# A change to a kernel

A Trainium2 kernel in raw Bass for eight cores. Each change is traced through the code before it is run; then its result is given, and at the end why.

## The inputs

From the reference program:

~~~python
kernel_name = 'mk_decoder_preln_d2_seqx_r8_25a1ff'
~~~

The reference program's inputs, by name, type and shape, before any split over the cores:

~~~text
x: float32 [16, 256, 128]
ctx_1024: float32 [16, 64, 128]
itok_BxSx64_0_2047: int32 [16, 256, 64]
mask_Bx1xSxS2_fk1: float32 [16, 1, 256, 64]
L0_attn_Wkv: float32 [128, 2048]
L0_attn_bkv: float32 [2048]
L0_attn_Wq: float32 [128, 1024]
L0_attn_bq: float32 [1024]
L0_attn_Wp: float32 [1024, 128]
L0_attn_bp: float32 [128]
L0_xattn_W_q: float32 [128, 128]
L0_xattn_W_kv_down: float32 [128, 128]
L0_xattn_W_kv_up: float32 [256, 128]
L0_xattn_W_out: float32 [128, 128]
L0_ffn_ln_scale: float32 [128]
L0_ffn_ln_bias: float32 [128]
L0_ffn_gate_w: float32 [8, 128]
L0_ffn_Wg: float32 [8, 128, 256]
L0_ffn_Wu: float32 [8, 128, 256]
L0_ffn_Wd: float32 [8, 256, 128]
L0_ffn_sWg: float32 [128, 256]
L0_ffn_sWu: float32 [128, 256]
L0_ffn_sWd: float32 [256, 128]
L1_attn_f_in_w: float32 [644, 128]
L1_attn_f_conv_w: float32 [384, 4]
L1_attn_f_conv_b: float32 [384]
L1_attn_f_dt_bias: float32 [4]
L1_attn_f_A_log: float32 [4]
L1_attn_f_Dp: float32 [4]
L1_attn_f_norm_w: float32 [256]
L1_attn_f_out_w: float32 [128, 256]
L1_attn_b_in_w: float32 [644, 128]
L1_attn_b_conv_w: float32 [384, 4]
L1_attn_b_conv_b: float32 [384]
L1_attn_b_dt_bias: float32 [4]
L1_attn_b_A_log: float32 [4]
L1_attn_b_Dp: float32 [4]
L1_attn_b_norm_w: float32 [256]
L1_attn_b_out_w: float32 [128, 256]
L1_xattn_W_q: float32 [128, 1024]
L1_xattn_W_k: float32 [128, 1024]
L1_xattn_W_v: float32 [128, 1024]
L1_xattn_W_o: float32 [1024, 128]
L1_ffn_gate_w: float32 [128, 8]
L1_ffn_gate_b: float32 [8]
L1_ffn_expert_w: float32 [8, 128, 128]
L1_ffn_expert_b: float32 [8, 128]
~~~

## The kernel

This version passes the check below. Parts that the changes do not touch are left out, as marked.

~~~python
from contextlib import ExitStack
import concourse.bass as bass
from concourse import mybir
F32 = mybir.dt.float32
F32R = mybir.dt.float32r
I32 = mybir.dt.int32
BF16 = mybir.dt.bfloat16
ALU = mybir.AluOpType
ACT = mybir.ActivationFunctionType
AX = mybir.AxisListType.X
LN_EXP = "natural_log_exp_and_others"
NCORES = 8
P = 128
BALL, S, D = 16, 256, 128
B = BALL // NCORES
U = S // P
NT = B * U
TOK = NT * P
K = 64
EPS = 1e-5
class Scope:
    def __init__(self, nc, stack, prefix, sems):
        self.nc, self.stack, self.prefix, self.sems = nc, stack, prefix, sems
    def sb(self, name, shape, dt=F32):
        return self.stack.enter_context(self.nc.sbuf_tensor(f"{self.prefix}_{name}", shape, dt))
    def ps(self, name, shape, dt=F32):
        return self.stack.enter_context(self.nc.psum_tensor(f"{self.prefix}_{name}", shape, dt))
    def sem(self, name):
        self.sems.append(self.nc.alloc_semaphore(f"{self.prefix}_{name}"))
        return self.sems[-1]
def bcast(ap, n, where):
    return ap.unsqueeze(where).to_broadcast(list(ap.shape[:where]) + [n] + list(ap.shape[where:]))
def product(pe, out, lhsT, rhs):
    for n, (a, b) in enumerate(((0, 1), (1, 0), (0, 0))):
        mm = pe.matmul(out, lhsT(a), rhs(b), start=(n == 0), stop=(n == 2))
    return mm
def keep_busy(pe, out, operand, n):
    for _ in range(n):
        pe.matmul(out, operand, operand, start=True, stop=True)
# ... lines 40 to 46 left out
class Norm:
    def __init__(self, m, name, n, sems):
        self.n, self.sems = n, sems
# ... lines 50 to 53 left out
        self.base = sems.n_counted
# ... lines 55 to 59 left out
    def finish(self, dve):
        dve.wait_ge(self.sems.counted, self.base + self.n)
        for t in range(self.n):
            dve.bn_aggr(self.mv[:, t, :], self.stats[:, t, :]).then_inc(self.sems.counted, 1)
# ... lines 64 to 74 left out
class Weights:
# ... lines 76 to 85 left out
    def wait(self, eng, group):
        eng.wait_ge(self.loaded[group], 16 * len(self.groups[group]))
class CounterBuffers:
    PACK, BITS = 3, 7
    GROUPS = -(-K // PACK)
    BATCH = GROUPS // 2
# ... lines 92 to 103 left out
def row_counter(b, m, w, bias):
    NEVER = -1e30
    PACK, BITS, GROUPS, BATCH = b.PACK, b.BITS, b.GROUPS, b.BATCH
# ... lines 107 to 145 left out
    def unpack(dve):
        base = 11 + 2 * (BATCH + 1)
# ... lines 148 to 167 left out
class ExpertHalves:
    def __init__(self, keep, w):
        self.raw = [w["ge_wg"], w["ge_wu"]]
        _, self.experts, f = w.dram["ge_wg"].shape
# ... lines 172 to 174 left out
        self.xnT = keep.sb("rows_normed_T", [D, TOK])
# ... lines 176 to 194 left out
    def normalise(self, dve, norm, x, u):
        norm.ready(dve)
        for b in range(B):
            norm.tile(dve, self.xn[:, B * u + b, :], x[:, B * u + b, :], b).then_inc(self.xn_ready, 1)
    def turn(self, pe, ident, bank, u):
        pe.wait_ge(self.xn_ready, B * u + B)
        for b in range(B):
            mm = pe.transpose(bank[:, P * b : P * b + P], self.xn[:, B * u + b, :], ident[:, :])
        mm.then_inc(self.xn_turned, 1)
    def copy_turned(self, act, bank, u):
        some = slice(B * P * u, B * P * u + B * P)
# ... lines 206 to 208 left out
    def split(self, dve, u):
        some = slice(B * P * u, B * P * u + B * P)
# ... lines 211 to 213 left out
    def copy_high(self, act, i):
        n, some = self.parts[i]
        act.activation(self.halves[n][:, 0, some, :], self.raw[n][:, some, :], ACT.Copy).then_inc(self.high, 1)
    def subtract(self, dve, i):
        n, some = self.parts[i]
        dve.wait_ge(self.high, i + 1)
        dve.tensor_tensor(self.halves[n][:, 1, some, :], self.raw[n][:, some, :], self.halves[n][:, 0, some, :], ALU.subtract).then_inc(self.low, 1)
class CrossContext:
    H, HD = 16, 64
    HP = H // 2
# ... lines 224 to 227 left out
        self.valued = keep.sb("valued", [P, B, self.HP, D])
        self.mask_halves = keep.sb("mask_halves", [P, 2, NT, K], F32R)
        self.ident = keep.sb("ident_rounded", [P, P], F32R)
    def begin(self, m, banks):
        self.blocks = {n: m.sb(f"{n}_blocks", [P, B, self.HP, 2, K]) for n in ("key", "value")}
        self.banks = banks
# ... lines 234 to 244 left out
        pool.tensor_copy(self.ident[:, :], self.w["ident"][:, :]).then_inc(self.mask_low, 1)
    def project(self, pe, which):
# ... lines 247 to 250 left out
        weight = self.w["xa_wk" if which == "key" else "xa_wv"]
# ... lines 252 to 256 left out
    def copy_blocks(self, act, which, half):
        act.wait_ge(self.project_mm, (2 if which == "value" else 0) + half + 1)
        for e in range(2):
            src = self.banks[half].rearrange("p (c b k) -> p c b k", c=4, b=B)
            act.activation(self.blocks[which][:, :, 4 * half : 4 * half + 4, e, :].rearrange("p b c k -> p c b k"), src,
                           ACT.Identity, scale=self.w["ga_pmask"][:, e : e + 1]).then_inc(self.block_ready, 1)
    def fold(self, pe, j):
# ... lines 264 to 267 left out
        bank = self.banks[j % 2]
# ... lines 269 to 279 left out
    def copy_folded(self, act, j):
        act.wait_ge(self.fold_mm, j + 1)
        bank = self.banks[j % 2]
# ... lines 283 to 289 left out
class SelfBuffers:
    H, HD = 16, 64
    HP, Q = H // 2, B * H
    PP = P // BALL
    NALL = S // PP
    HT = NALL // U
    def __init__(self, nc, sems):
        H, HP, Q, HT, NALL = self.H, self.HP, self.Q, self.HT, self.NALL
# ... lines 298 to 313 left out
            self.xnT = m.sb("xnT", [D, 2, NT * P], F32R)
# ... lines 315 to 320 left out
            self.probsT = m.sb("probsT", [P, U, HT, 2 * Q])
            self.xall = m.sb("x_all", [P, NALL, D])
            self.qk = m.sb("queries", [D, S // 2, B, H, 2])
class GatheredKeys:
    H, HD = 16, 8
    HP, VW = H // 2, 2 * (HD + 1)
# ... lines 327 to 331 left out
def attentions(nc, block, stack, x, ident, w, sems, own_norm, all_norm, ga_norms, next_norms, bias, sa, gathered, halves, cross):
    H, HD, HP, Q, PP, NALL, HT = sa.H, sa.HD, sa.HP, sa.Q, sa.PP, sa.NALL, sa.HT
# ... lines 334 to 338 left out
    xall, xallT, xnT, ah, mh, qk, yT = sa.xall, sa.xallT, sa.xnT, sa.ah, sa.mh, sa.qk, sa.yT
    wqT, wkT, one, idle, ccol, qbias = sa.wqT, sa.wkT, sa.one, sa.idle, sa.ccol, sa.qbias
    spread, probsT, shifted, probs = sa.spread, sa.probsT, sa.shifted, sa.probs
# ... lines 342 to 344 left out
    IN = HT // 2
    banks = m.ps("banks", [P, 8, 512])
# ... lines 347 to 351 left out
    scored, soft, exp_ready, probsT_ready = (m.sem(n) for n in ("scored", "soft", "exp_ready", "probsT_ready"))
    attended, o_copied, projected, x_out = (m.sem(n) for n in ("attended", "o_copied", "projected", "x_out"))
# ... lines 354 to 380 left out
    GH, GD, GP, VW = gathered.H, gathered.HD, gathered.HP, gathered.VW
# ... lines 382 to 386 left out
    glogits = g.sb("logits", [P, GH, K])
# ... lines 388 to 390 left out
    gprobsT = g.sb("probsT", [P, 2, GP, P])
# ... lines 392 to 394 left out
    ps_s = banks[:, 4:6, :].rearrange("p n (h k) -> p (n h) k", k=K)
# ... lines 396 to 405 left out
    gscored, logits_ready, max_ready, shifted_ready = (g.sem(n) for n in ("scored", "logits_ready", "max_ready", "shifted_ready"))
    gexp_ready, probs_turned, gprobsT_ready = (g.sem(n) for n in ("exp_ready", "probs_turned", "probsT_ready"))
    gattended, rinv_ready, o_ready = g.sem("attended"), g.sem("rinv_ready"), g.sem("o_ready")
# ... lines 409 to 443 left out
    def _(pe):
# ... lines 445 to 454 left out
        def fold_queries(half):
            pe.wait_ge(qk_loaded[half], 32)
            for i in range(4):
                for n in (2 * half, 2 * half + 1):
                    h = heads[4 * n + i]
                    r, c = HD * (h % 2), h // 2
                    bank, at = place(h)
# ... lines 462 to 469 left out
        def turn(j):
            n, last = 4 * j // CT, (4 * j + 3) % CT
            pe.wait_ge(xn_ready, OWN_TILES * n + min(OWN_TILES, last + 1))
            if last >= OWN_TILES:
                pe.wait_ge(xn_pool, (CT - OWN_TILES) * n + last + 1 - OWN_TILES)
            if j >= 2:
                pe.wait_ge(xallT_ready, j - 1)
            else:
                pe.wait_ge(qbias_ready, 1)
            for i in range(4):
                mm = pe.transpose(psum_bank[x_bank[j % 2]][:, P * i : P * i + P], xall[:, 4 * j + i, :], ident[:, :])
            mm.then_inc(xn_turned, 1)
# ... lines 482 to 514 left out
        def scores(u, some):
# ... lines 516 to 562 left out
        def attend(u, half, some):
            for i in some:
                if i == 0 and half == 0:
                    pe.wait_ge(probsT_ready, u + 1)
                    if u:
                        pe.wait_ge(o_copied, 7)
                        pe.wait_ge(key_ready, 1)
                        pe.wait_ge(val_ready, 1)
                    else:
                        pe.wait_ge(m_ready, 4)
                if i == 0 and half == 1:
                    pe.wait_ge(o_copied, 8 * u + 1)
                for k in range(4):
                    rows, i_u = slice(2 * BALL * k, 2 * BALL * k + 2 * BALL), IN * half + i
                    mm = pe.matmul(psum_bank[o_banks[u][half][k]][:, 2 * Q * i : 2 * Q * i + 2 * Q], xall[rows, HT * u + i_u, :],
                                   probsT[rows, u, i_u, :], start=True, stop=True)
            if i == IN - 1:
                mm.then_inc(attended, 1)
# ... lines 581 to 626 left out
        def turn_probs(n, half):
            if half == 0:
                pe.wait_ge(gexp_ready, n + 1)
            if n:
                pe.wait_ge(gprobsT_ready, 2 * n + half - 1)
            elif half:
                pe.wait_ge(x_out, NT)
            for c in range(4 * half, 4 * half + 4):
                mm = pe.transpose(ps_p[:, c, :], gprobs[:, n % 2, P * c : P * c + P], ident[:, :])
            mm.then_inc(probs_turned, 1)
# ... lines 637 to 776 left out
        def copy_o(u, half, some=range(4)):
# ... lines 778 to 844 left out
        for half in range(2):
# ... lines 846 to 867 left out
    def _(dve):
# ... lines 869 to 901 left out
        def softmax(u):
            dve.wait_ge(scored, u + 1)
            logits = psum_bank[s_bank[u]].rearrange("p (g t) -> p g t", t=BALL)
# ... lines 905 to 924 left out
        def add(u):
            dve.wait_ge(y_turned, u + 1)
            some = slice(B * u, B * u + B)
# ... lines 928 to 937 left out
        def take_values():
            dve.wait_ge(val_mm, 1)
            dst = vals[:, :, :, :].rearrange("p b c (e w) -> p (b c) e w", e=2)[:, :, :, 0:GD]
            src = ps_v.rearrange("p b (c e d) -> p (b c) e d", e=2, d=GD)
# ... lines 942 to 963 left out
        def gather_add(u):
            dve.wait_ge(gprojected, u + 1)
            some = slice(B * u, B * u + B)
# ... lines 967 to 1004 left out
def gated_experts(nc, block, stack, x, ident, w, sems, norms, next_norms, halves, rows, done):
    E, F, TOP = 8, 256, 2
# ... lines 1007 to 1013 left out
    xnT, xT = halves.xnT, halves.xT
    gt = m.sb("gate", [P, 16, NT, E])
    gs = m.sb("gate_stats", [P, 14, NT])
    weight = m.sb("weight", [P, NT, E])
# ... lines 1018 to 1020 left out
    ps_y = [m.ps(f"ps_y{n}", [P, NT, D]) for n in range(3)]
    ps_l = m.ps("ps_l", [P, 512])
    logits_mm = m.sem("logits_mm")
    gated, gate_root, gate_exp = m.sem("gated"), m.sem("gate_root"), m.sem("gate_exp")
# ... lines 1025 to 1092 left out
    def _(dve):
# ... lines 1094 to 1114 left out
        def choose(n, step):
# ... lines 1116 to 1125 left out
            dve.tensor_tensor(pick, mark, bcast(first, E, 2), ALU.is_equal).then_inc(gated, 1)
# ... lines 1127 to 1130 left out
        def weigh():
# ... lines 1132 to 1135 left out
            dve.tensor_reduce(gs[:, 9, :], g(13), AX, ALU.add).then_inc(gated, 1)
            dve.wait_ge(gated, 24)
            dve.tensor_scalar(gs[:, 10, :], gs[:, 9, :], EPS, None, ALU.add).then_inc(gated, 1)
            dve.wait_ge(gated, 25)
            dve.reciprocal(gs[:, 11, :], gs[:, 10, :]).then_inc(gated, 1)
            dve.wait_ge(gated, 26)
            dve.tensor_tensor(weight[:, :, :], g(13), bcast(gs[:, 11, :], E, 2), ALU.mult).then_inc(gated, 1)
# ... lines 1143 to 1151 left out
        def add(e):
# ... lines 1153 to 1155 left out
            if e == 0:
                dve.tensor_tensor(x[:, :, :], x[:, :, :], ps_y[0][:, :, :], ALU.add).then_inc(added, 1)
            else:
                for t in range(NT):
                    op = dve.scalar_tensor_tensor(x[:, t, :], ps_y[e % 3][:, t, :], weight[:, t, e - 1 : e], x[:, t, :], ALU.mult, ALU.add)
# ... lines 1161 to 1171 left out
        for u in range(U):
            dve.wait_ge(last_mm, u + 1)
            for t in range(B * u, B * u + B):
                dve.scalar_tensor_tensor(x[:, t, :], ps_y[(NE - 1 + u) % 3][:, t, :], weight[:, t, NE - 2 : NE - 1], x[:, t, :],
                                         ALU.mult, ALU.add).then_inc(last_added, 1)
            for t in range(B * u, B * u + B):
                dve.wait_ge(last_added, t + 1)
                next_norms[u].count(dve, x[:, t, :], t % B)
            next_norms[u].finish(dve)
        for u in range(U):
            rows.normalise(dve, next_norms[u], x, range(B * u, B * u + B))
# ... lines 1183 to 1189 stand in the diff
    FAR = -120.0
    m = Scope(nc, stack, "ss", sems)
    dirs = "fb"
    m.sb("rows_kept", [P, 2, NT, D])
    xnT = rows.xnT
    rows.begin(m)
    pad = m.sb("padded", [P, DIRS, CH, B, S + TAPS - 1])
    acc = m.sb("convolved", [P, DIRS, CH, B, S])
    xs = m.sb("xs", [P, DIRS, CH, B, S])
    cs = m.sb("c_rows", [P, DIRS, NT * P])
    sz = m.sb("silu_z", [P, DIRS, NT, INNER])
    xb = m.sb("x_and_b", [P, DIRS, NT, INNER + STATE])
    sc = m.sb("scores", [P, DIRS, NT, P])
    small = m.sb("small", [P, 10, DIRS, NT, HEADS])
    aneg = m.sb("a_neg", [P, DIRS, HEADS])
    ow = m.sb("out_w", [P, DIRS, 2, D])
# ... lines 1206 to 1219 left out
    y_out = m.sb("y_out", [P, DIRS, NT, D])
    ssq = m.sb("sum_squares", [P, DIRS, NT])
    mean = m.sb("mean_square", [P, DIRS, NT])
    ln_mean = m.sb("ln_mean", [P, DIRS, NT])
    rms = m.sb("inverse_rms", [P, DIRS, NT])
    padded = m.sem("padded")
    in_mm, in_ready, z_mm, z_ready, dt_ready = (m.sem(n) for n in ("in_mm", "in_ready", "z_mm", "z_ready", "dt_ready"))
    own_tap, dt_mm = m.sem("own_tap"), m.sem("dt_mm")
    conv, xs_ready, c_mm, c_ready = (m.sem(n) for n in ("conv", "xs_ready", "c_mm", "c_ready"))
    g_mm, g_ready, turned_in, xb_ready = (m.sem(n) for n in ("g_mm", "g_ready", "turned_in", "xb_ready"))
    prep, a_sem, masked_ready, d_mm, ex_ready = (m.sem(n) for n in ("prep", "act_prep", "a_masked_ready", "d_mm", "ex_ready"))
    edge_ready, u_ready, mt_ready, ud_ready = (m.sem(n) for n in ("edge_ready", "u_ready", "mt_ready", "ud_ready"))
    state_mm, state_ready, inter_mm, inter_ready = (m.sem(n) for n in ("state_mm", "state_ready", "inter_mm", "inter_ready"))
    y_mm, y2_ready, y3_ready, xd_ready = (m.sem(n) for n in ("y_mm", "y2_ready", "y3_ready", "xd_ready"))
    sq_ready, turned, yT_ready, out_mm, out_ready = (m.sem(n) for n in ("sq_ready", "turned", "yT_ready", "out_mm", "out_ready"))
    meant, inv, added, summed = m.sem("meant"), m.sem("inverted"), m.sem("added"), m.sem("summed")
    banks = [m.ps(f"ps{n}", [P, 512]) for n in range(8)]
# ... lines 1237 to 1242 stand in the diff
    inclusive = lambda d: w[f"{dirs[d]}_inclusive"]
    conv_w, conv_b = lambda d: w[f"{dirs[d]}_conv_w"], lambda d: w[f"{dirs[d]}_conv_b"]
    dt, a = small[:, 8, :, :, :], small[:, 9, :, :, :]
    def tile(v, q):
        d, b = v // B, v % B
        return d, U * b + (1 - q if d else q)
# ... lines 1249 to 1253 left out
    @block.gpsimd
    def _(pool):
        for d in range(DIRS):
            pool.memset(pad[:, d, :, :, hole(d) : hole(d) + TAPS - 1], 0.0).then_inc(padded, 1)
        w.wait(pool, "ss")
        pool.wait_ge(prep, 9)
        def mask_decays(v, q):
# ... lines 1261 to 1263 left out
            pool.tensor_tensor(an[:, q, :, :], bcast(inclusive(d)[:, :], HEADS, 1), bcast(a[:, d, g, :], P, 2), ALU.mult).then_inc(masked_ready, 1)
        def skip(v, q):
            d, g = tile(v, q)
            if v:
                pool.wait_ge(y2_ready, 2 * v + q - 1)
            pool.wait_ge(xb_ready, NT * d + g + 1)
            view = xb[:, d, g, 0:INNER].rearrange("p (h d) -> p h d", h=HEADS)
            pool.tensor_tensor(xd[:, q, :, :], view, bcast(w["ss_dp"][:, d, :], HEADDIM, 2), ALU.mult).then_inc(xd_ready, 1)
        mask_decays(0, 0)
        mask_decays(0, 1)
        for v in range(NV):
# ... lines 1275 to 1280 left out
    def _(pe):
        w.wait(pe, "ss")
        def project(d):
            win = w[f"{dirs[d]}_in"]
            for c in range(CH):
# ... lines 1286 to 1288 left out
                pe.matmul(ps_in[c][:, :], win[:, INNER + P * c : INNER + P * c + P], xnT[:, :], start=True, stop=True).then_inc(in_mm, 1)
# ... lines 1290 to 1344 left out
        def carry(v, q):
            d, g = tile(v, q)
            if q == 0:
                if v:
                    pe.wait_ge(inter_ready, v)
                pe.wait_ge(ud_ready, v + 1)
                pe.matmul(ps_s[0:STATE, 0:INNER], xb[:, d, g, INNER:], ud[:, :, :], start=True, stop=True).then_inc(state_mm, 1)
            else:
                pe.wait_ge(state_ready, v + 1)
                pe.matmul(ps_s[:, INNER : 2 * INNER], cs[0:STATE, d, P * g : P * g + P], st[:, :], start=True, stop=True).then_inc(inter_mm, 1)
        def turn(v, q):
            n = 2 * v + q
            pe.wait_ge(y3_ready, n + 1)
            if v:
                pe.wait_ge(out_ready, n - 1)
            for c in range(2):
                mm = pe.transpose(ps_t[q][:, P * c : P * c + P], y3[:, q, P * c : P * c + P], ident[:, :])
            mm.then_inc(turned, 1)
        def out(v, q):
            pe.wait_ge(yT_ready, 2 * v + q + 1)
            for c in range(2):
                mm = pe.matmul(ps_t[q][:, INNER : INNER + D], yT[:, q, c, :], ow[:, v // B, c, :], start=(c == 0), stop=(c == 1))
            mm.then_inc(out_mm, 1)
        pe.wait_ge(prep, 9)
        pe.wait_ge(z_ready, 2 * DIRS)
        pe.wait_ge(in_ready, DIRS * CH)
        pe.wait_ge(own_tap, DIRS * CH)
# ... lines 1372 to 1383 left out
        for v in range(NV):
# ... lines 1385 to 1390 left out
            if v:
                turn(v - 1, 1)
            if v < NV - 1:
# ... lines 1394 to 1397 left out
            if v == 0:
                pe.wait_ge(xb_ready, DIRS * NT)
                pe.wait_ge(g_ready, DIRS)
            within(v, 1)
            turn(v, 0)
            if v < NV - 1:
# ... lines 1404 to 1415 stand in the diff
        act.activation(aneg[:, :, :], w["ss_a_log"][:, :, :], ACT.Exp).then_inc(a_sem, 1)
        act.wait_ge(prep, 4)
        act.activation(small[:, 3, :, :, :], small[:, 2, :, :, :], ACT.Exp, scale=-1.0).then_inc(a_sem, 1)
        act.wait_ge(a_sem, 2)
        act.activation(small[:, 4, :, :, :], small[:, 3, :, :, :], ACT.Ln, bias=1.0).then_inc(a_sem, 1)
        act.preload_act_table(ACT.Silu)
        act.wait_ge(padded, DIRS)
        def copy_projections(d):
            for c in range(CH):
                act.wait_ge(in_mm, CH * d + c + 1)
                act.activation(pad[:, d, c, :, first(d) : first(d) + S], ps_in[c][:, :].rearrange("p (b s) -> p b s", b=B), ACT.Copy).then_inc(in_ready, 1)
                act.activation(acc[:, d, c, :, :], ps_in[c][:, :].rearrange("p (b s) -> p b s", b=B), ACT.Identity,
                               scale=conv_w(d)[:, c, TAPS - 1 : TAPS], bias=conv_b(d)[:, c : c + 1]).then_inc(own_tap, 1)
# ... lines 1429 to 1431 left out
        def features(d, c):
            act.wait_ge(conv, (TAPS - 1) * (CH * d + c + 1))
            act.activation(xs[:, d, c, :, :], acc[:, d, c, :, :], ACT.Silu).then_inc(xs_ready, 1)
        def copy_c(d):
            act.wait_ge(c_mm, d + 1)
            act.activation(cs[:, d, :], ps_c[:, :], ACT.Copy).then_inc(c_ready, 1)
        def copy_turned(d, g):
            act.wait_ge(turned_in, NT * d + g + 1)
            act.activation(xb[:, d, g, :], ps_turned[d][g % 2][:, 0 : INNER + STATE], ACT.Copy).then_inc(xb_ready, 1)
# ... lines 1441 to 1453 left out
        def decays(v, q):
# ... lines 1455 to 1458 left out
            act.activation(ex[:, q, :, :], ps_d[q][:, :].rearrange("p (h i) -> p h i", h=HEADS), ACT.Exp).then_inc(ex_ready, 1)
            if v:
                act.wait_ge(ud_ready if q == 0 else inter_ready, v)
            act.activation(eb[:, q, :], ps_e[:, 0:HEADS], ACT.Exp).then_inc(edge_ready, 1)
        def copy_state(v):
# ... lines 1464 to 1466 left out
            act.activation(st[:, :], ps_s[0:STATE, 0:INNER], ACT.Copy).then_inc(state_ready, 1)
# ... lines 1468 to 1471 left out
        def copy_gated(v, q):
# ... lines 1473 to 1476 left out
            act.activation(yT[:, q, :, :], ps_t[q][:, 0:INNER].rearrange("p (c j) -> p c j", c=2), ACT.Copy).then_inc(yT_ready, 1)
        def invert_rms(d, some, n):
            act.wait_ge(meant, n)
            act.activation(ln_mean[:, d, some], mean[:, d, some], ACT.Ln).then_inc(inv, 1)
            act.wait_ge(inv, 2 * n - 1)
            act.activation(rms[:, d, some], ln_mean[:, d, some], ACT.Exp, scale=-0.5).then_inc(inv, 1)
# ... lines 1483 to 1489 stand in the diff
            act.activation(y_out[:, d, g, :], ps_t[q][:, INNER : INNER + D], ACT.Copy).then_inc(out_ready, 1)
        decays(0, 0)
        copy_c(1)
        copy_turned(1, 0)
        copy_turned(1, 1)
        decays(0, 1)
        for v in range(NV - 1):
# ... lines 1497 to 1512 left out
        copy_state(NV - 1)
        square(NV - 2, 1)
        copy_gated(NV - 2, 1)
        invert_rms(*pair(NV - 2), NV - 1)
        square(NV - 1, 0)
        copy_out(NV - 2, 1)
        copy_gated(NV - 1, 0)
        invert_rms(*single(NV - 1, 0), NV)
# ... lines 1521 to 1528 left out
    def _(dve):
        w.wait(dve, "ss")
        def convolve(d):
            for c in range(CH):
                dve.wait_ge(in_ready, CH * d + c + 1)
                dve.wait_ge(own_tap, CH * d + c + 1)
                for n in range(TAPS - 1):
                    at = TAPS - 1 - n if d else n
                    src, dst = pad[:, d, c, :, at : at + S], acc[:, d, c, :, :]
                    if n:
                        dve.wait_ge(conv, (TAPS - 1) * (CH * d + c) + n)
                    dve.scalar_tensor_tensor(dst, src, conv_w(d)[:, c, n : n + 1], dst, ALU.mult, ALU.add).then_inc(conv, 1)
        def mask_scores(d):
            dve.wait_ge(g_mm, d + 1)
            dve.tensor_tensor(sc[:, d, :, :], ps_c[:, :].rearrange("p (g i) -> p g i", g=NT), bcast(inclusive(d)[:, :], NT, 1), ALU.mult).then_inc(g_ready, 1)
        dve.wait_ge(dt_mm, 1)
        dve.tensor_copy(small[:, 7, :, :, :].rearrange("p d g h -> p g d h"),
                        ps_dt[:, 0 : DIRS * NT * HEADS].rearrange("p (g d h) -> p g d h", d=DIRS, h=HEADS)).then_inc(dt_ready, 1)
# ... lines 1547 to 1594 left out
        def gate(v, q):
            d, g = tile(v, q)
            n = 2 * v + q
            if q == 1:
                dve.wait_ge(added, v + 1)
            else:
                dve.wait_ge(xd_ready, n + 1)
            skip = y1[:, :] if q else flat(xd[:, 0, :, :])
            dve.wait_ge(y_mm, n + 1)
            dve.tensor_tensor(y2[:, q, :], ps_y[q][:, 0:INNER], skip, ALU.add).then_inc(y2_ready, 1)
            dve.wait_ge(y2_ready, n + 1)
            if v:
                dve.wait_ge(turned, n - 1)
                dve.wait_ge(sq_ready, n - 1)
            dve.tensor_tensor(y3[:, q, :], y2[:, q, :], sz[:, d, g, :], ALU.mult).then_inc(y3_ready, 1)
# ... lines 1610 to 1637 left out
        for v in range(NV - 1):
            for q in range(2):
# ... lines 1640 to 1642 left out
                if v == 0 and q == 0:
                    mask_scores(1)
                    dve.wait_ge(g_ready, DIRS)
# ... lines 1646 to 1665 left out
class Rows:
    def __init__(self, keep):
        self.xn = keep.sb("rows", [P, NT, D])
        self.xnT = keep.sb("rows_T", [D, TOK])
# ... lines 1670 to 1672 left out
    def normalise(self, dve, norm, x, tiles):
        norm.ready(dve)
        for i, t in enumerate(tiles):
            norm.tile(dve, self.xn[:, t, :], x[:, t, :], i).then_inc(self.ready, 1)
    def turn(self, pe, ident, bank, tiles):
        self.n_ready += len(tiles)
        pe.wait_ge(self.ready, self.n_ready)
        for i, t in enumerate(tiles):
            mm = pe.transpose(bank[:, P * i : P * i + P], self.xn[:, t, :], ident[:, :])
        mm.then_inc(self.turned, 1)
    def copy(self, act, bank, columns):
        self.n_turned += 1
        act.wait_ge(self.turned, self.n_turned)
        act.activation(columns, bank[:, 0 : B * P].rearrange("p (i q) -> p i q", q=P), ACT.Copy).then_inc(self.xnT_ready, 1)
class ThresholdExperts:
    E, THRESHOLD = 8, 0.1
    G = NT // 2
    STEPS = 11
    def __init__(self, m, x, ident, w, norms, small, large):
        E = self.E
        self.x, self.ident, self.w, self.norms = x, ident, w, norms
        self.ps_t, self.ps_l = small
        self.ps_e = large
        self.xn = m.sb("te_xn", [P, NT, D])
        self.xnT = m.sb("te_xnT", [D, NT, P])
        self.gt = m.sb("te_gate", [P, 5, NT, E])
        self.gs = m.sb("te_gate_stats", [P, 6, NT])
# ... lines 1700 to 1716 stand in the diff
        pe.wait_ge(self.xn_ready, self.G * g + self.G)
        for i, t in enumerate(self.tiles(g)):
            mm = pe.transpose(self.ps_t[g][:, P * i : P * i + P], self.xn[:, t, :], self.ident[:, :])
        mm.then_inc(self.xn_turned, 1)
    def gate_logits(self, pe, g):
        self.w.wait(pe, "te")
        pe.wait_ge(self.xnT_ready, g + 1)
# ... lines 1724 to 1740 stand in the diff
        mm.then_inc(self.bias_mm, 1)
    def invert(self, act, g):
        self.norms[g].invert(act)
    def copy_turned(self, act, g):
        act.wait_ge(self.xn_turned, g + 1)
        act.activation(self.xnT[:, self.some(g), :], self.ps_t[g][:, 0 : self.G * P].rearrange("p (t q) -> p t q", q=P), ACT.Copy).then_inc(self.xnT_ready, 1)
    def exp(self, act, g):
        act.wait_ge(self.gated, self.STEPS * g + 3)
        act.activation(self.gt[:, 2, self.some(g), :], self.gt[:, 1, self.some(g), :], ACT.Exp).then_inc(self.gate_exp, 1)
# ... lines 1750 to 1810 stand in the diff
    m.sb("rows_kept", [P, 2, NT, D])
    xnT = rows.xnT[:, :].rearrange("d (t q) -> d t q", q=P)
    rowmax = m.sb("rowmax", [P, 2, H])
    shifted = m.sb("shifted", [P, 2, H, K])
    probs = m.sb("probs", [P, 2, H, K])
# ... lines 1816 to 1822 stand in the diff
    ps_y = [m.ps(f"ps_y{n}", [P, 512]) for n in range(2)]
    scored, max_ready, shifted_ready = (m.sem(n) for n in ("scored", "max_ready", "shifted_ready"))
    exp_ready, summed, rinv_ready, normed_ready = (m.sem(n) for n in ("exp_ready", "summed", "rinv_ready", "normed_ready"))
    probs_turned, probsT_ready, attended, x_out = (m.sem(n) for n in ("probs_turned", "probsT_ready", "attended", "x_out"))
    last_normed = m.sem("last_normed_ready")
    te = ThresholdExperts(m, x, ident, w, next_norms,
                          [(ps_s[1][:, 8 * n : 8 * n + 8, :].rearrange("p h k -> p (h k)"), ps_y[n]) for n in range(2)],
                          [ps_s[0][:, :, :].rearrange("p (e f) k -> p e (f k)", f=2), ps_a2])
    def scale(eng, n, done):
        i = n % 2
        eng.wait_ge(rinv_ready, n + 1)
        if n >= 2:
            eng.wait_ge(probs_turned, 2 * (n - 2) + 2)
        eng.tensor_tensor(normed[:, i, :].rearrange("p (h k) -> p h k", h=H), probs[:, i, :, :], bcast(rinv[:, i, :], K, 2),
                          ALU.mult).then_inc(done, 1)
    @block.gpsimd
# ... lines 1839 to 1853 stand in the diff
                               start=False, stop=True)
            mm.then_inc(scored, 1)
        def turn_probs(n):
            pe.wait_ge(*((last_normed, 1) if n == NT - 1 else (normed_ready, n + 1)))
            if n:
                pe.wait_ge(probsT_ready, 2 * n)
            for c in range(HP):
# ... lines 1861 to 1893 stand in the diff
        def exp(n):
            act.wait_ge(shifted_ready, n + 1)
            if n >= 2:
# ... lines 1897 to 1907 stand in the diff
            copy_probs(n)
            if n + 2 < NT:
                exp(n + 2)
        te.invert(act, 0)
# ... lines 1912 to 1922 stand in the diff
            i = n % 2
            dve.wait_ge(scored, n + 1)
            if n >= 2:
                dve.wait_ge(exp_ready, n - 1)
            dve.tensor_reduce(rowmax[:, i, :], ps_s[i][:, :, :], AX, ALU.max).then_inc(max_ready, 1)
            dve.wait_ge(max_ready, n + 1)
            dve.tensor_tensor(shifted[:, i, :, :], ps_s[i][:, :, :], bcast(rowmax[:, i, :], K, 2), ALU.subtract).then_inc(shifted_ready, 1)
        def invert(n):
# ... lines 1931 to 1935 left out
            dve.tensor_reduce(rowsum[:, i, :], probs[:, i, :, :], AX, ALU.add).then_inc(summed, 1)
            dve.wait_ge(summed, n + 1)
            dve.reciprocal(rinv[:, i, :], rowsum[:, i, :]).then_inc(rinv_ready, 1)
        def add(n):
            dve.wait_ge(attended, n + 1)
            dve.tensor_tensor(x[:, n, :], x[:, n, :], ps_y[n % 2][:, 0:D], ALU.add).then_inc(x_out, 1)
            dve.wait_ge(x_out, n + 1)
            next_norms[n // te.G].count(dve, x[:, n, :], n % te.G)
# ... lines 1944 to 1948 left out
        shift(3)
        invert(2)
        add(0)
        invert(3)
        scale(dve, NT - 1, last_normed)
        add(1)
# ... lines 1955 to 1971 stand in the diff
GROUPS = {
    "own": ("x", "ident"),
    "sa_bq": ("sa_bq",),
    "sa_vp": ("sa_wvT", "sa_wp", "sa_bv", "sa_bp"),
    "idx": ("idx",),
# ... lines 1977 to 1982 left out
    "te": ("te_gw", "te_gb", "te_ew", "te_eb"),
}
def decoder(nc, dram, out_dram):
    sems = []
    with ExitStack() as stack:
        m = Scope(nc, stack, "g", sems)
        w = Weights(m, dram, GROUPS)
        x, ident = w["x"], w["ident"]
        stored = m.sem("stored")
# ... lines 1992 to 1997 left out
        xa_norms = [Norm(m, f"xa{b}", U, norm_sems) for b in range(B)]
        norm = {}
        for n in ("te0", "te1"):
            norm[n] = Norm(m, n, NT // 2, norm_sems)
        def run(stage, *args):
            with ExitStack() as own, nc.Block() as block:
                stage(nc, block, own, x, ident, w, stage_sems, *args)
# ... lines 2005 to 2009 left out
        bias = m.sb("row_bias", [P, NT, K])
        sa = SelfBuffers(nc, sems)
        with ExitStack() as until_cross:
            cross = CrossContext(Scope(nc, until_cross, "xa", sems), w)
            with ExitStack() as under_experts:
                rows = Rows(Scope(nc, under_experts, "g", sems))
            with ExitStack() as until_experts:
                halves = ExpertHalves(Scope(nc, until_experts, "ge", sems), w)
                gathered = GatheredKeys(Scope(nc, until_experts, "ga", sems))
                halves.xT = Scope(nc, until_experts, "ge", sems).sb("rows_T_halves", [D, 2, TOK], F32R)
                run(attentions, own_norm, all_norm, ga_norms, ge_norms, bias, sa, gathered, halves, cross)
# ... lines 2021 to 2027 stand in the diff
    import numpy as np
    import concourse.bacc as bacc
    from concourse.bass_utils import run_bass_kernel_spmd
    c = np.ascontiguousarray
    rows = lambda v: c(np.broadcast_to(v[None], (P,) + v.shape))
    cols = lambda v: c(v.reshape(-1, P).T)
# ... lines 2034 to 2037 left out
    tiles = lambda v: c(v.reshape((B, U, P) + v.shape[2:]).transpose(2, 1, 0, 3).reshape(P, NT, v.shape[2]))
# ... lines 2039 to 2043 left out
    shared = {
# ... lines 2045 to 2051 left out
        "ga_pmask": (k[:, None] // K == np.arange(2)[None]).astype(np.float32),
# ... lines 2053 to 2057 left out
        "ge_order": rows(np.arange(8, 0, -1, dtype=np.float32)),
# ... lines 2059 to 2090 left out
~~~

## The check

Each version is built for the chip and then run in the instruction-level simulator with its race detector on. The run must end, and the outputs must be finite and agree with the reference within bounds. A version can fail by a data race, a semaphore race, a deadlock, NaN or inf, wrong values, a read of memory that it has not written, or a refusal by the build. The simulator fills memory that was never written with NaN and refuses most reads of bytes that still belong to an earlier tile.

## Change 1, to the kernel above

~~~diff
--- before.py
+++ after.py
@@ -1183,7 +1183,11 @@
 INNER, STATE, TAPS, HEADS = 256, 64, 4, 4
 HEADDIM = INNER // HEADS
 CONV = INNER + 2 * STATE
-def state_space(nc, block, stack, x, ident, w, sems, next_norms, rows):
+def put_mask(pe, cross, banks, n):
+    for half in range(2):
+        for part in range(2):
+            pe.matmul(banks[half], cross.ident[:, :], bcast(cross.mask_halves[:, part, n, :], 8, 1), start=(part == 0), stop=False)
+def state_space(nc, block, stack, x, ident, w, sems, next_norms, rows, cross):
     CH = CONV // P
     DIRS = 2
     NV = DIRS * B
@@ -1237,6 +1241,7 @@
     ps_in, ps_z, ps_dt, ps_c = banks[0:3], banks[3:5], banks[5], banks[6]
     ps_turned = [[banks[7], banks[5]], [banks[7], banks[3]]]
     ps_d, ps_y, ps_e, ps_s, ps_t = banks[0:2], banks[2:4], banks[4], banks[5], banks[6:8]
+    turned_rows = [ps_s, ps_e]
     hole = lambda d: S if d else 0
     first = lambda d: 0 if d else TAPS - 1
     strict = lambda d: w[f"{dirs[d]}_strict"]
@@ -1404,12 +1409,18 @@
                 decays(v + 1, 1)
             out(v, 0)
         turn(NV - 1, 1)
+        as_heads = lambda bank: bank[:, :].rearrange("p (h k) -> p h k", h=8)
+        pe.wait_ge(ex_ready, DIRS * NT)
+        put_mask(pe, cross, [as_heads(banks[n]) for n in (0, 1)], 0)
+        out(NV - 1, 1)
+        pe.wait_ge(y2_ready, DIRS * NT)
+        put_mask(pe, cross, [as_heads(banks[n]) for n in (2, 3)], 1)
+        pe.wait_ge(edge_ready, DIRS * NT)
         keep_busy(pe, ps_e[:, 0:P], ident[:, :], 2)
-        out(NV - 1, 1)
-        keep_busy(pe, ps_e[:, 0:P], ident[:, :], 5)
-        rows.turn(pe, ident, banks[0], [B * q for q in range(U)])
-        rows.turn(pe, ident, banks[1], [B * q + 1 for q in range(U)])
-        keep_busy(pe, ps_e[:, 0:P], ident[:, :], 4)
+        pe.wait_ge(inter_ready, NV)
+        rows.turn(pe, ident, turned_rows[0], [B * q for q in range(U)])
+        rows.turn(pe, ident, turned_rows[1], [B * q + 1 for q in range(U)])
+        keep_busy(pe, ps_t[0][:, 384:512], ident[:, :], 4)
     @block.scalar
     def _(act):
         w.wait(act, "ss")
@@ -1483,7 +1494,7 @@
         def invert_rows(b):
             next_norms[b].invert(act)
         def copy_rows(b):
-            rows.copy(act, banks[b], rows.xnT[:, :].rearrange("d (u b q) -> d b u q", b=B, u=U)[:, b, :, :])
+            rows.copy(act, turned_rows[b], rows.xnT[:, :].rearrange("d (u b q) -> d b u q", b=B, u=U)[:, b, :, :])
         def copy_out(v, q):
             d, g = tile(v, q)
             act.wait_ge(out_mm, 2 * v + q + 1)
@@ -1700,17 +1711,20 @@
         self.weight = m.sb("te_weight", [P, NT, E])
         self.wT = m.sb("te_weightT", [E, NT, P])
         self.acc = m.sb("te_acc", [P, 2, NT, D])
+        self.bias = m.sb("te_bias", [P, NT, D])
+        self.both = m.sb("te_both", [P, NT, D])
         self.xn_ready, self.xn_turned, self.xnT_ready = (m.sem(f"te_{n}") for n in ("xn_ready", "xn_turned", "xnT_ready"))
         self.logits_mm, self.gated, self.gate_exp = (m.sem(f"te_{n}") for n in ("logits_mm", "gated", "gate_exp"))
         self.turned, self.wT_ready, self.expert_mm = (m.sem(f"te_{n}") for n in ("turned", "wT_ready", "expert_mm"))
-        self.summed, self.bias_mm, self.biased, self.x_out = (m.sem(f"te_{n}") for n in ("summed", "bias_mm", "biased", "x_out"))
+        self.summed, self.bias_mm, self.bias_ready = (m.sem(f"te_{n}") for n in ("summed", "bias_mm", "bias_ready"))
+        self.both_ready, self.x_out, self.last_out = (m.sem(f"te_{n}") for n in ("both_ready", "x_out", "last_x_out"))
     def tiles(self, g):
         return range(self.G * g, self.G * g + self.G)
     def some(self, g):
         return slice(self.G * g, self.G * g + self.G)
     def store(self, sp, out_dram, stored):
         for t in range(NT):
-            sp.wait_ge(self.x_out, t + 1)
+            sp.wait_ge(*((self.last_out, 1) if t == NT - 1 else (self.x_out, t + 1)))
             sp.dma_start(out_dram[:, t, :], self.x[:, t, :]).then_inc(stored, 16)
         sp.wait_ge(stored, 16 * NT)
     def turn(self, pe, g):
@@ -1724,17 +1738,18 @@
         for i, t in enumerate(self.tiles(g)):
             mm = pe.matmul(self.ps_l[g][:, self.E * i : self.E * i + self.E], self.xnT[:, t, :], self.w["te_gw"][:, :], start=True, stop=True)
         mm.then_inc(self.logits_mm, 1)
-    def experts(self, pe, t):
-        if t >= 2:
+    def experts(self, pe, t, n):
+        if t >= 2 and n == 0:
             pe.wait_ge(self.summed, self.E * (t - 1))
-        for n in range(2):
-            mm = pe.matmul(self.ps_e[t % 2][:, 4 * n : 4 * n + 4, :], self.xnT[:, t, :], self.w["te_ew"][:, 512 * n : 512 * n + 512], start=True, stop=True)
-        mm.then_inc(self.expert_mm, 1)
-    def biases(self, pe, g):
+        mm = pe.matmul(self.ps_e[t % 2][:, 4 * n : 4 * n + 4, :], self.xnT[:, t, :], self.w["te_ew"][:, 512 * n : 512 * n + 512], start=True, stop=True)
+        if n:
+            mm.then_inc(self.expert_mm, 1)
+    def turn_weights(self, pe, g):
         pe.wait_ge(self.gated, self.STEPS * (g + 1))
         for i, t in enumerate(self.tiles(g)):
             mm = pe.transpose(self.ps_l[g][0 : self.E, P + P * i : 2 * P + P * i], self.weight[:, t, :], self.ident[:, :])
         mm.then_inc(self.turned, 1)
+    def biases(self, pe, g):
         pe.wait_ge(self.wT_ready, g + 1)
         for i, t in enumerate(self.tiles(g)):
             mm = pe.matmul(self.ps_t[g][:, 256 + D * i : 256 + D * i + D], self.wT[:, t, :], self.w["te_eb"][:, :], start=True, stop=True)
@@ -1750,61 +1765,75 @@
     def copy_weights(self, act, g):
         act.wait_ge(self.turned, g + 1)
         act.activation(self.wT[:, self.some(g), :], self.ps_l[g][0 : self.E, P : P + self.G * P].rearrange("p (t q) -> p t q", q=P), ACT.Copy).then_inc(self.wT_ready, 1)
+    def copy_biases(self, act, g):
+        act.wait_ge(self.bias_mm, g + 1)
+        act.activation(self.bias[:, self.some(g), :], self.ps_t[g][:, 256 : 256 + self.G * D].rearrange("p (t d) -> p t d", d=D), ACT.Copy).then_inc(self.bias_ready, 1)
+    def add_up(self, pool, t):
+        pool.wait_ge(self.summed, self.E * (t + 1))
+        pool.tensor_tensor(self.both[:, t, :], self.acc[:, 0, t, :], self.acc[:, 1, t, :], ALU.add).then_inc(self.both_ready, 1)
+        pool.wait_ge(self.both_ready, t + 1)
+        pool.wait_ge(self.bias_ready, t // self.G + 1)
+        pool.tensor_tensor(self.x[:, t, :], self.both[:, t, :], self.bias[:, t, :], ALU.add).then_inc(self.x_out, 1)
     def statistics(self, dve, g):
         self.norms[g].finish(dve)
     def normalise(self, dve, g):
         self.norms[g].ready(dve)
         for i, t in enumerate(self.tiles(g)):
             self.norms[g].tile(dve, self.xn[:, t, :], self.x[:, t, :], i).then_inc(self.xn_ready, 1)
-    def gate(self, dve, g):
+    def gate(self, dve, g, k):
         E, gated, base = self.E, self.gated, self.STEPS * g
         gt = lambda n: self.gt[:, n, self.some(g), :]
         gs = lambda n: self.gs[:, n, self.some(g)]
-        self.w.wait(dve, "te")
-        dve.wait_ge(self.logits_mm, g + 1)
-        dve.tensor_tensor(gt(0), self.ps_l[g][:, 0 : self.G * E].rearrange("p (g e) -> p g e", e=E), bcast(self.w["te_gb"][:, :], self.G, 1), ALU.add).then_inc(gated, 1)
-        dve.wait_ge(gated, base + 1)
-        dve.tensor_reduce(gs(0), gt(0), AX, ALU.max).then_inc(gated, 1)
-        dve.wait_ge(gated, base + 2)
-        dve.tensor_tensor(gt(1), gt(0), bcast(gs(0), E, 2), ALU.subtract).then_inc(gated, 1)
-        dve.wait_ge(self.gate_exp, g + 1)
-        dve.tensor_reduce(gs(1), gt(2), AX, ALU.add).then_inc(gated, 1)
-        dve.wait_ge(gated, base + 4)
-        dve.reciprocal(gs(2), gs(1)).then_inc(gated, 1)
-        dve.wait_ge(gated, base + 5)
-        dve.tensor_tensor(gt(3), gt(2), bcast(gs(2), E, 2), ALU.mult).then_inc(gated, 1)
-        dve.wait_ge(gated, base + 6)
-        dve.scalar_tensor_tensor(gt(4), gt(3), self.THRESHOLD, gt(3), ALU.is_ge, ALU.mult).then_inc(gated, 1)
-        dve.wait_ge(gated, base + 7)
-        dve.tensor_reduce(gs(3), gt(4), AX, ALU.add).then_inc(gated, 1)
-        dve.wait_ge(gated, base + 8)
-        dve.scalar_tensor_tensor(gs(4), gs(3), 0.0, gs(3), ALU.is_equal, ALU.add).then_inc(gated, 1)
-        dve.wait_ge(gated, base + 9)
-        dve.reciprocal(gs(5), gs(4)).then_inc(gated, 1)
-        dve.wait_ge(gated, base + 10)
-        dve.tensor_tensor(self.weight[:, self.some(g), :], gt(4), bcast(gs(5), E, 2), ALU.mult).then_inc(gated, 1)
-        dve.wait_ge(gated, base + 11)
-    def sum(self, dve, t):
-        E = self.E
-        dve.wait_ge(self.expert_mm, t + 1)
-        for e in range(E):
-            into, src = self.acc[:, e % 2, t, :], self.ps_e[t % 2][:, e, :]
-            if e == 0:
-                op = dve.scalar_tensor_tensor(into, src, self.weight[:, t, 0:1], self.x[:, t, :], ALU.mult, ALU.add)
-            elif e == 1:
-                op = dve.tensor_scalar(into, src, self.weight[:, t, 1:2], None, ALU.mult)
-            else:
-                dve.wait_ge(self.summed, E * t + e - 1)
-                op = dve.scalar_tensor_tensor(into, src, self.weight[:, t, e : e + 1], into, ALU.mult, ALU.add)
-            op.then_inc(self.summed, 1)
-    def finish(self, dve, g):
-        dve.wait_ge(self.summed, self.E * self.G * (g + 1))
-        dve.wait_ge(self.bias_mm, g + 1)
-        dve.tensor_tensor(self.acc[:, 0, self.some(g), :], self.acc[:, 0, self.some(g), :],
-                          self.ps_t[g][:, 256 : 256 + self.G * D].rearrange("p (t d) -> p t d", d=D), ALU.add).then_inc(self.biased, 1)
-        dve.wait_ge(self.biased, g + 1)
-        for t in self.tiles(g):
-            dve.tensor_tensor(self.x[:, t, :], self.acc[:, 0, t, :], self.acc[:, 1, t, :], ALU.add).then_inc(self.x_out, 1)
+        if k == 0:
+            dve.wait_ge(self.logits_mm, g + 1)
+            logits = self.ps_l[g][:, 0 : self.G * E].rearrange("p (g e) -> p g e", e=E)
+            op = dve.tensor_tensor(gt(0), logits, bcast(self.w["te_gb"][:, :], self.G, 1), ALU.add)
+        else:
+            dve.wait_ge(gated, base + k)
+        if k == 1:
+            op = dve.tensor_reduce(gs(0), gt(0), AX, ALU.max)
+        elif k == 2:
+            op = dve.tensor_tensor(gt(1), gt(0), bcast(gs(0), E, 2), ALU.subtract)
+        elif k == 3:
+            dve.wait_ge(self.gate_exp, g + 1)
+            op = dve.tensor_reduce(gs(1), gt(2), AX, ALU.add)
+        elif k == 4:
+            op = dve.reciprocal(gs(2), gs(1))
+        elif k == 5:
+            op = dve.tensor_tensor(gt(3), gt(2), bcast(gs(2), E, 2), ALU.mult)
+        elif k == 6:
+            op = dve.scalar_tensor_tensor(gt(4), gt(3), self.THRESHOLD, gt(3), ALU.is_ge, ALU.mult)
+        elif k == 7:
+            op = dve.tensor_reduce(gs(3), gt(4), AX, ALU.add)
+        elif k == 8:
+            op = dve.scalar_tensor_tensor(gs(4), gs(3), 0.0, gs(3), ALU.is_equal, ALU.add)
+        elif k == 9:
+            op = dve.reciprocal(gs(5), gs(4))
+        elif k == 10:
+            op = dve.tensor_tensor(self.weight[:, self.some(g), :], gt(4), bcast(gs(5), E, 2), ALU.mult)
+        op.then_inc(gated, 1)
+    def sum(self, dve, t, e):
+        E, g = self.E, t // self.G
+        if e == 0:
+            dve.wait_ge(self.expert_mm, t + 1)
+            dve.wait_ge(self.gated, self.STEPS * (g + 1))
+        elif e >= 2:
+            dve.wait_ge(self.summed, E * t + e - 1)
+        into, src, scale = self.acc[:, e % 2, t, :], self.ps_e[t % 2][:, e, :], self.weight[:, t, e : e + 1]
+        if e == 0:
+            op = dve.scalar_tensor_tensor(into, src, scale, self.x[:, t, :], ALU.mult, ALU.add)
+        elif e == 1 and t == NT - 1:
+            dve.wait_ge(self.bias_ready, g + 1)
+            op = dve.scalar_tensor_tensor(into, src, scale, self.bias[:, t, :], ALU.mult, ALU.add)
+        elif e == 1:
+            op = dve.tensor_scalar(into, src, scale, None, ALU.mult)
+        else:
+            op = dve.scalar_tensor_tensor(into, src, scale, into, ALU.mult, ALU.add)
+        op.then_inc(self.summed, 1)
+    def finish(self, dve):
+        t = NT - 1
+        dve.wait_ge(self.summed, self.E * NT)
+        dve.tensor_tensor(self.x[:, t, :], self.acc[:, 0, t, :], self.acc[:, 1, t, :], ALU.add).then_inc(self.last_out, 1)
 def cross_attention(nc, block, stack, x, ident, w, sems, next_norms, cross, rows, out_dram, stored):
     H, HP = cross.H, cross.HP
     m = Scope(nc, stack, "xa", sems)
@@ -1816,7 +1845,7 @@
     rowsum = m.sb("rowsum", [P, 2, H])
     rinv = m.sb("rinv", [P, 2, H])
     normed = m.sb("normed", [P, 2, H * K])
-    probsT = m.sb("probsT", [P, HP, P])
+    probsT = m.sb("probsT", [P, 2, HP, P])
     ps_s = [m.ps(f"ps_s{n}", [P, H, K]) for n in range(2)]
     ps_a2 = m.ps("ps_a", [P, HP, P])
     ps_a = [ps_a2[:, HP // 2 * n : HP // 2 * n + HP // 2, :] for n in range(2)]
@@ -1839,15 +1868,10 @@
     def _(pool):
         for n in range(NT - 1):
             scale(pool, n, normed_ready)
+        for t in range(NT - 1):
+            te.add_up(pool, t)
     @block.tensor
     def _(pe):
-        def put_mask(n):
-            if n >= 2:
-                pe.wait_ge(shifted_ready, n - 1)
-            for half in range(2):
-                for part in range(2):
-                    pe.matmul(ps_s[n % 2][:, 8 * half : 8 * half + 8, :], cross.ident[:, :], bcast(cross.mask_halves[:, part, n, :], 8, 1),
-                              start=(part == 0), stop=False)
         def scores(n):
             for half in range(2):
                 mm = pe.matmul(ps_s[n % 2][:, 8 * half : 8 * half + 8, :], xnT[:, n, :], cross.keyed[:, n % B, 8 * half : 8 * half + 8, :],
@@ -1861,33 +1885,44 @@
                 mm = pe.transpose(ps_a2[:, c, :], normed[:, n % 2, P * c : P * c + P], ident[:, :])
                 if c % 4 == 3:
                     mm.then_inc(probs_turned, 1)
-        def attend(n):
+        def attend(n, half):
+            if n >= 2 and half == 0:
+                pe.wait_ge(x_out, n - 1)
+            pe.wait_ge(probsT_ready, 2 * n + half + 1)
+            for c in range(4 * half, 4 * half + 4):
+                mm = pe.matmul(ps_y[n % 2][:, 0:D], probsT[:, n % 2, c, :], cross.valued[:, n % B, c, :], start=(c == 0), stop=(c == HP - 1))
+            if half:
+                mm.then_inc(attended, 1)
+        for n in range(NT):
             if n >= 2:
-                pe.wait_ge(x_out, n - 1)
-            for c in range(HP):
-                if c % 4 == 0:
-                    pe.wait_ge(probsT_ready, 2 * n + c // 4 + 1)
-                mm = pe.matmul(ps_y[n % 2][:, 0:D], probsT[:, c, :], cross.valued[:, n % B, c, :], start=(c == 0), stop=(c == HP - 1))
-            mm.then_inc(attended, 1)
-        for n in range(NT):
-            put_mask(n)
+                pe.wait_ge(shifted_ready, n - 1)
+                put_mask(pe, cross, [ps_s[n % 2][:, 8 * half : 8 * half + 8, :] for half in range(2)], n)
             scores(n)
         for n in range(NT - 1):
             turn_probs(n)
-            attend(n)
-        turn_probs(NT - 1)
+            attend(n, 0)
+            if n == NT - 2:
+                turn_probs(NT - 1)
+            attend(n, 1)
         pe.wait_ge(shifted_ready, NT)
         te.turn(pe, 0)
-        attend(NT - 1)
+        attend(NT - 1, 0)
         te.gate_logits(pe, 0)
-        te.experts(pe, 0)
+        attend(NT - 1, 1)
+        te.experts(pe, 0, 0)
+        te.experts(pe, 0, 1)
         pe.wait_ge(probsT_ready, 2 * NT)
-        te.experts(pe, 1)
+        te.experts(pe, 1, 0)
+        te.turn(pe, 1)
+        te.experts(pe, 1, 1)
+        te.gate_logits(pe, 1)
+        te.turn_weights(pe, 0)
         te.biases(pe, 0)
-        te.turn(pe, 1)
-        te.gate_logits(pe, 1)
-        te.experts(pe, 2)
-        te.experts(pe, 3)
+        te.experts(pe, 2, 0)
+        te.experts(pe, 2, 1)
+        te.experts(pe, 3, 0)
+        te.turn_weights(pe, 1)
+        te.experts(pe, 3, 1)
         te.biases(pe, 1)
     @block.scalar
     def _(act):
@@ -1897,11 +1932,11 @@
                 act.wait_ge(normed_ready, n - 1)
             act.activation(probs[:, n % 2, :, :], shifted[:, n % 2, :, :], ACT.Exp).then_inc(exp_ready, 1)
         def copy_probs(n):
-            if n:
-                act.wait_ge(attended, n)
+            if n >= 2:
+                act.wait_ge(attended, n - 1)
             for half in range(2):
                 act.wait_ge(probs_turned, 2 * n + half + 1)
-                act.activation(probsT[:, 4 * half : 4 * half + 4, :], ps_a[half], ACT.Copy).then_inc(probsT_ready, 1)
+                act.activation(probsT[:, n % 2, 4 * half : 4 * half + 4, :], ps_a[half], ACT.Copy).then_inc(probsT_ready, 1)
         exp(0)
         exp(1)
         for n in range(NT - 1):
@@ -1912,11 +1947,13 @@
         copy_probs(NT - 1)
         te.copy_turned(act, 0)
         te.exp(act, 0)
-        te.copy_weights(act, 0)
         te.invert(act, 1)
         te.copy_turned(act, 1)
+        te.copy_weights(act, 0)
         te.exp(act, 1)
+        te.copy_biases(act, 0)
         te.copy_weights(act, 1)
+        te.copy_biases(act, 1)
     @block.vector
     def _(dve):
         def shift(n):
@@ -1955,17 +1992,27 @@
         te.statistics(dve, 0)
         te.normalise(dve, 0)
         add(2)
-        te.gate(dve, 0)
+        w.wait(dve, "te")
+        for k in range(3):
+            te.gate(dve, 0, k)
         add(3)
         te.statistics(dve, 1)
-        te.sum(dve, 0)
+        for k in range(3, 8):
+            te.gate(dve, 0, k)
         te.normalise(dve, 1)
-        te.sum(dve, 1)
-        te.finish(dve, 0)
-        te.gate(dve, 1)
-        te.sum(dve, 2)
-        te.sum(dve, 3)
-        te.finish(dve, 1)
+        for k in range(8, te.STEPS):
+            te.gate(dve, 0, k)
+        for e in range(te.E):
+            te.sum(dve, 0, e)
+        for e in range(te.E):
+            te.sum(dve, 1, e)
+            te.gate(dve, 1, e)
+        for k in range(te.E, te.STEPS):
+            te.gate(dve, 1, k)
+        for t in (2, 3):
+            for e in range(te.E):
+                te.sum(dve, t, e)
+        te.finish(dve)
     @block.sync
     def _(sp):
         te.store(sp, out_dram, stored)
@@ -2021,7 +2068,7 @@
                 done = list(stage_sems)
                 stage_sems.clear()
                 run(gated_experts, ge_norms, ss_norms, halves, rows, done)
-            run(state_space, xa_norms, rows)
+            run(state_space, xa_norms, rows, cross)
             run(cross_attention, [norm["te0"], norm["te1"]], cross, rows, out_dram, stored)
         wipe(sems + stage_sems)
 def kernel(**inp):
~~~

### Trace

1. The hunks in order.
 - A module-level `put_mask`; `state_space` takes `cross`.
 - `turned_rows = [ps_s, ps_e]` (banks 5 and 4).
 - The `state_space` PE tail: masks for tiles 0 and 1 go into banks 0-3, waits on `ex_ready`, `y2_ready`, `edge_ready` and `inter_ready` are new, and the last `keep_busy` moves to `ps_t[0][:, 384:512]`.
 - `copy_rows` reads `turned_rows`.
 - `ThresholdExperts`: `te_bias` and `te_both`, semaphores `bias_ready`, `both_ready`, `last_out`. `experts` is split by n, `biases` splits off `turn_weights`, and `copy_biases` and `add_up` are new. `gate` and `sum` go step by step, and `finish` handles the last tile only.
 - `cross_attention`: `probsT` gets two slots, pool runs `add_up`, `attend` is split in halves, and PE, ACT and DVE are reordered.
 - The call passes `cross`.

2. Masks in banks 0 and 1. `ps_d = banks[0:2]` is read by `decays`, which increments `ex_ready` once per (v, q). With NV = 4 that is 8, and `pe.wait_ge(ex_ready, DIRS * NT)` is 8. Can the wait hang? `turn(NV - 1, 1)` before it already needs `y3_ready` 8, from work that precedes the tail. Row turns used to write banks 0 and 1; they and their copies now use `turned_rows`. Closed.

3. Banks 2 and 3. `ps_y[q]` is read by `gate`, which increments `y2_ready`; 8 is the total, and y3 number 8 follows y2 number 8. Shapes: `as_heads` gives [128, 8, 64], 512 columns or one bank; the moving operand is [128, 64] broadcast to [128, 8, 64]. Both operands are the F32R tensors that the removed function used. `mask_halves` and `ident` were allocated in `until_cross`, still open here, and were filled in an earlier stage.

4. Banks 4 and 5. `ps_e` is read by the `eb` exponentials, 8 increments of `edge_ready`, awaited before `keep_busy`. `ps_s` is read by `copy_state`, awaited by `carry(v, 1)`, and by the reader behind `inter_ready`, awaited at NV = 4. That reader's body is left out, but `carry` uses the same semaphore at v for reuse. The rows of b=0 go to bank 5 and of b=1 to bank 4, and no `keep_busy` writes either afterwards.

5. Does `keep_busy(pe, ps_t[0][:, 384:512], ...)` meet ACT in bank 6? The Trainium skill's PSUM page makes disjoint columns of one bank collide across engines, so columns do not help. The last ACT read is `copy_gated(3, 0)`. The PE has first passed `rows.turn` for b=1, which needs normalised rows whose x includes the outputs of v=3 (d=1, b=1), both q. The addition lines are left out, but the data needs `out(3, 0)`, which waits on `yT_ready` 7 from that copy. Closed by the wait on `self.ready`.

6. Do the masks survive into the next stage? `state_space` holds eight one-bank tensors, so nothing else is live in PSUM. The next stage allocates `ps_s` (2 + 2 banks), `ps_a` (2) and `ps_y` (1 + 1), so `ps_s[0]` is banks 0-1 and `ps_s[1]` banks 2-3, if addresses are handed out upward in both stages. After `put_mask` nothing writes banks 0-3. The PSUM page says the written-bits belong to physical PSUM and persist, so `scores(0)` and `scores(1)` with `start=False` add onto the mask.
 Could the accumulate be refused because the bytes were written under another name? DVE's reads follow a full write of the bank under `ps_s`. The accumulate goes by the bits, which the simulator follows. The skill does not say how an ownership check treats it, so a risk remains.

7. Score loop: n = 0 and 1 go straight to scores. n = 2 waits `shifted_ready` 1, then masks banks 0-1; n = 3 waits 2, then banks 2-3. Each slot's previous reader is complete.

8. `probsT` slots. `copy_probs(2)` waits `attended` 1 and `copy_probs(3)` waits 2, so each slot's last reader is done. `attend(2, 0)` needs `x_out` 1 and `probsT_ready` 5. Then `turn_probs(3)` needs `last_normed` 1 and `probsT_ready` 6. DVE issues `scale(dve, 3)` after `add(0)` and before `add(1)`, and it needs `rinv_ready` 4 and `probs_turned` 4; ACT's `copy_probs(2)` precedes `te.invert`. No cycle. The open sum in bank 6 is untouched by transposes into banks 4-5.

9. Is `ps_l[0]` equal to `ps_y[0]`, so that `gate_logits(0)` could overwrite what `add(2)` reads? `self.ps_t, self.ps_l = small` unpacks a list of two pairs: `ps_t = (bank 2, bank 6)` and `ps_l = (bank 3, bank 7)`. Logits 0 go to bank 3, behind `shifted_ready` 4. The suspicion ends there. `te.turn(1)` writes bank 6 after `xn_ready` 4, after `add(2)`. `gate_logits(1)` writes bank 7 after `xnT_ready` 2, after `add(3)`.

10. Later banks. `turn_weights(0)` writes bank 3 after `gated` 11; `turn_weights(1)` writes bank 7 after 22, long after the logits were read. `biases(0)` writes bank 2 columns 256:512 after `wT_ready` 1, and ACT had copied that bank before. `biases(1)` does the same in bank 6. `experts(1, 0)` writes bank 4 after `probsT_ready` 8, `experts(2, 0)` bank 0 after `summed` 8, and `experts(3, 0)` bank 4 after 16. The split leaves `expert_mm` on n=1 only, one per tile.

11. Deadlock walk. DVE gate 0 steps 0-2 need `logits_mm` 1, from PE after ACT's `copy_turned(0)`. Step 3 needs `gate_exp` 1, which needs `gated` 3. `normalise(1)` needs ACT's `invert(1)`, placed after `exp(0)`. PE turns tile group 1, ACT copies it, and logits 2 arrive. ACT's `copy_weights(0)` needs `turned` 1, which needs `gated` 11, reached before `sum(0, 0)`. `exp(1)` then needs `gated` 14, after gate 1 steps 0-2; step 3 waits for it. `copy_weights(1)` needs PE past `summed` 16 and `gated` 22, both reached before tile 2's sums. `sum(3, 1)` needs `bias_ready` 2, and PE's `biases(1)` depends only on `wT_ready` 2. No cycle.

12. Gate arithmetic: k = 0..10 gives 11 increments, with waits at `base + k` for k >= 1. The removed final wait reappears as `gated >= 11 * (g + 1)` in `sum` e=0. The removed `w.wait` is now once before step 0. In `sum`, e=2 of tile 1 waits 9 (e=0 done) and e=7 waits 14. DVE's queue is strict FIFO and interleaved gate steps do not touch `summed`.

13. `add_up(t)` for t = 0..2 waits `summed` 8, 16, 24, adds the two accumulators, waits `both_ready` t+1 (what the GPSIMD page requires between Pool instructions, at least across cores), then waits `bias_ready` 1, 1, 2. All operands are SBUF, legal on Pool. x[t] was last read by `sum(t, 0)`, before that count. Tile 3 takes the bias at e=1 and is stored after `last_out` 1; the others after `x_out` 1, 2, 3. Each bias is added once.

14. Space: the cross stage grows by 4 KiB (`probsT`) plus 2 + 2 KiB. The total cannot be formed from printed lines. `state_space` does not grow. Two semaphores more.

15. Weighing: no ordering fault, hang or wrong count was found. The riskiest access is the accumulate of `scores(0)` and `scores(1)` onto masks left by the previous stage. It closes on the persistent bits, on `put_mask`'s `start=(part == 0), stop=False`, and on rows now turned through `turned_rows`. What is left is equal bank placement and the treatment of the old name. The forecast is a pass.

Verdict before the run: it passes the check (chance of passing: 80 in 100).

### Result

The version read memory that it had not written, or went out of bounds.

~~~text
RuntimeError: Attempt to read data for psum tensor xa_ps_s0 (id: 18) accessed memory that's potentially conflicting with
  - ss_ps0 (line 27, 
~~~

## Trying a fix

Step 6 of the trace left this open. The read of `xa_ps_s0` is the accumulate of `scores(0)`; `ss_ps0`, where the cut message stops, is bank 0 holding the mask. One pair of allocations must carry banks 0-3 through both stages, so mask and score share a name.

~~~diff
--- before.py
+++ after.py
@@ -1238,5 +1238,6 @@
     sq_ready, turned, yT_ready, out_mm, out_ready = (m.sem(n) for n in ("sq_ready", "turned", "yT_ready", "out_mm", "out_ready"))
     meant, inv, added, summed = m.sem("meant"), m.sem("inverted"), m.sem("added"), m.sem("summed")
-    banks = [m.ps(f"ps{n}", [P, 512]) for n in range(8)]
+    banks = [cross.ps_s[n // 2][:, 8 * (n % 2) : 8 * (n % 2) + 8, :].rearrange("p h k -> p (h k)") for n in range(4)]
+    banks += [m.ps(f"ps{n}", [P, 512]) for n in range(4, 8)]
     ps_in, ps_z, ps_dt, ps_c = banks[0:3], banks[3:5], banks[5], banks[6]
     ps_turned = [[banks[7], banks[5]], [banks[7], banks[3]]]
@@ -1847,5 +1848,5 @@
     normed = m.sb("normed", [P, 2, H * K])
     probsT = m.sb("probsT", [P, 2, HP, P])
-    ps_s = [m.ps(f"ps_s{n}", [P, H, K]) for n in range(2)]
+    ps_s = cross.ps_s
     ps_a2 = m.ps("ps_a", [P, HP, P])
     ps_a = [ps_a2[:, HP // 2 * n : HP // 2 * n + HP // 2, :] for n in range(2)]
@@ -2069,4 +2070,6 @@
                 stage_sems.clear()
                 run(gated_experts, ge_norms, ss_norms, halves, rows, done)
+            scores_kept = Scope(nc, until_cross, "xa", sems)
+            cross.ps_s = [scores_kept.ps(f"ps_s{n}", [P, cross.H, K]) for n in range(2)]
             run(state_space, xa_norms, rows, cross)
             run(cross_attention, [norm["te0"], norm["te1"]], cross, rows, out_dram, stored)
~~~

Masks and scores now use the same two tensors, which stay allocated between the stages, so no earlier owner remains. PSUM totals stay at eight banks: four kept plus four in `state_space`, and four kept plus two for `ps_a` and two for `ps_y` afterwards. SBUF and counts are unchanged. The risks are a left-out line that needs a tensor where `banks[0:4]` now gives views, and a later fault that the early stop hid. Both look small. Chance of passing: 82 in 100.

The patched version passed the check.

The pass confirms that keeping one owner for banks 0-3 removes the refusal, and the shared tensors fix a placement that two allocations left to coincide. No instruction, wait or flag changes: where the two placements already coincided, a chip runs the same program before and after the patch, so the patch meets the check's ownership rule and mends no fault that a chip would then meet. "One pair of allocations must carry banks 0-3" is too strong: one four-bank tensor for both stages would also give mask and score one owner. The masks stay in the `state_space` tail, nothing is given up, and no printed line needs the same repair. The patched version was not run on a chip.

## Why change 1 failed

The rule that decides the case is that most reads through one tensor may not touch bytes still held by an earlier one. It comes from the stated check and the message. The message names no instruction, but the accumulate of `scores(0)` is the first printed access to `xa_ps_s0`, so an accumulating matmul counts as a read of its output. Before the change, `put_mask(n)` wrote each slot under the later name first. By the Trainium skill's PSUM page, data and written-bits persist in physical PSUM, so a chip would likely have added correctly if the addresses matched.

The trace in hindsight. Step 6 asked the right question, "Could the accumulate be refused because the bytes were written under another name?", and left it at "a risk remains", although the check itself states that the simulator refuses most reads of bytes that still belong to an earlier tile. The step let the written-bits alone govern a `start=False` matmul and treated only DVE's access as a read. Its remark that DVE reads after a full write does not help, because the accumulate comes first. Step 15 kept the old name as an open point, but closed the access on persistent bits, which answer for the chip and not for the simulator's ownership check. The patched version shows that the bits and counts were not at fault.

Step 13's "x[t] was last read by `sum(t, 0)`" is sound. The runs showed no second fault.

To carry over. When a change leaves data in PSUM for a later stage that allocates its own tensor there, treat a `start=False` matmul as a read and find a write under that same tensor before it; persistent written-bits do not satisfy the simulator's ownership check.
